# Mamba selective-scan block with a normalised MLP sandwich over 16 sequences

A Trainium2 kernel in raw Bass, and a series of changes to it. Each change is traced through the code, then its result is given.

The kernel walks 64 tiles of 256 tokens in a software pipeline: each engine runs its own `body` over 32 slots, with preparation, scan, post, MLP and store stages lagging one another by whole iterations. Two tiles form a chunk of 512 tokens, and one `half` of the scan stage handles 8 of the 16 state indices for 4 channel blocks `d`. ACT writes `decay` and Pool writes `inp` into a ring of 8 rows held as 4 pairs, and DVE scans a pair at a time into `h`, with column 0 of each pair's second row as a separator that restarts the recurrence. PE transposes `h` into `hT_bank`, DVE adds it into `acc` weighted by `c_tok`, and the end state goes to `state` for the next chunk. Semaphore counts such as `scan_done`, `inp_ready`, `hT_done` and `hid_used` order all of this.

## The inputs

The reference program's inputs, by name, type and shape:

~~~text
L0_attn_x: float32 [16, 1024, 256]
L0_attn_w_in: float32 [256, 1024]
L0_attn_conv_w: float32 [512, 1, 4]
L0_attn_conv_b: float32 [512]
L0_attn_w_xproj: float32 [512, 32]
L0_attn_w_dt: float32 [512, 512]
L0_attn_b_dt: float32 [512]
L0_attn_A_log: float32 [512, 16]
L0_attn_D: float32 [512]
L0_attn_w_out: float32 [512, 256]
L0_attn_ln_g: float32 [256]
L0_attn_ln_b: float32 [256]
L0_ffn_Win: float32 [256, 64]
L0_ffn_bin_: float32 [64]
L0_ffn_W1: float32 [64, 16]
L0_ffn_b1: float32 [64, 16]
L0_ffn_W2: float32 [64, 16]
L0_ffn_b2: float32 [64]
L0_ffn_Wout: float32 [64, 256]
L0_ffn_bout: float32 [256]
~~~

## The kernel

This version passes the check below. Parts that the changes do not touch are left out, as marked.

~~~python
from contextlib import ExitStack
import concourse.bass as bass
from concourse import mybir
F32 = mybir.dt.float32
ALU = mybir.AluOpType
ACT = mybir.ActivationFunctionType
P = 128
B, L, DM = 16, 1024, 256
DI, NS, TAPS = 512, 16, 4
KM, KD = DM // P, DI // P
TT, TC = 256, 512
SUB = TT // P
TILES = B * L // TT
HALF = 8
SLOTS = HALF * KD
M, INNER = 64, 16
HH = INNER // 2
EPS = 1e-5
EXP_CAP = 2.0 ** 60
RING = 8
PAIR = 2
HID = 4
ROWS = 4
DT_AT = (0, 1, 4, 5, 6, 7, 8, 9, 10, 11, 11, 12, 12, 13, 14, 14)
BC_AT = (2, 2, 3, 3)
XH_AT = (15, 15, 16, 16, 18, 19, 20, 21)
CONV_AT = (20, 20, 21, 22, 22, 23, 23, 24, 24, 25, 26, 26, 27, 28, 28, 29)
Z_AT = (25, 27, 29, 30)
PROJ_AT = (15, 16, 17, 17, 18, 18, 19, 19)
UNROLL = 3
LAG_B, LAG_SCAN, LAG_POST, LAG_FFN, LAG_STORE = 1, 3, 5, 6, 7
def at(slots, s):
    return [j for j, slot in enumerate(slots) if slot == s]
def bass_mamba_mlp_sandwich(nc, x, w_in, conv_w, conv_b, w_xproj, w_dt, b_dt, A_log, D, w_out,
                            ln_g, ln_b, Win, bin_, W1, b1, W2, b2, Wout, bout, out):
    with ExitStack() as ctx:
        def sb(name, *shape):
            return ctx.enter_context(nc.sbuf_tensor(name, list(shape), F32))
        def sem(name):
            return ctx.enter_context(nc.semaphore(name))
        b_rows = nc.dram_tensor("b_rows", [TILES, NS, TT], F32).ap()
        gates = nc.dram_tensor("gates", [TILES, P, SUB * DI], F32).ap()
# ... lines 43 to 79 left out
        xbD = sb("xbD", P, KD, TT)
        gate_w = sb("gate_w", P, SUB, DI)
        bc_rows = sb("bc_rows", 2 * NS, TT)
        e_sb = sb("e_sb", P, 2, TT)
        dt_sb = sb("dt_sb", P, 2, KD, TC)
        u_sb = sb("u_sb", P, 2, KD, TC)
        c_tok = sb("c_tok", P, 3 * NS, 2 * SUB)
        acc = sb("acc", P, 4 * SUB, DI)
        b_bc = sb("b_bc", P, ROWS, TC)
        decay = sb("decay", P, RING // PAIR, PAIR, 1 + TC)
        inp = sb("inp", P, RING // PAIR, PAIR, 1 + TC)
        h = sb("h", P, 2, KD, 1 + TC)
        state = sb("state", P, 2, NS, KD)
        gate_r = sb("gate_r", P, SUB, DI)
        xr = sb("xr", P, SUB, DM)
        yg = sb("yg", P, SUB, DI)
        ygT = sb("ygT", P, SUB, KD, P)
        xm = sb("xm", P, SUB, DM)
        r_sb = sb("r_sb", P, SUB, DM)
        r_stats = sb("r_stats", P, SUB, 6)
        r_mv = sb("r_mv", P, SUB, 2)
        r_std = sb("r_std", P, 2, SUB)
        rn = sb("rn", P, SUB, DM)
        x1 = sb("x1", P, 2, SUB, DM)
        x1_stats = sb("x1_stats", P, SUB, 6)
        x1_mv = sb("x1_mv", P, SUB, 2)
        x1_std = sb("x1_std", P, 2, SUB)
        x1n = sb("x1n", P, SUB, DM)
        x1nT = sb("x1nT", P, KM, TT)
        hid = sb("hid", P, HID, TT)
        gT = sb("gT", M + 1, TT)
        f_stats = sb("f_stats", P, SUB, 6)
        f_mv = sb("f_mv", P, SUB, 2)
        f_std = sb("f_std", P, 2, SUB)
        f_shift = sb("f_shift", P, SUB)
        fo = sb("fo", P, SUB, DM)
        x2 = sb("x2", P, SUB, DM)
        def bank(name):
            return ctx.enter_context(nc.psum_tensor(name, [P, 512], F32))
# ... lines 119 to 164 left out
        dt_ready = sem("dt_ready")
        u_ready = sem("u_ready")
        xbD_ready = sem("xbD_ready")
        xbDT_done = sem("xbDT_done")
        acc_init = sem("acc_init")
        b_bc_in = [sem(f"b_bc_in{i}") for i in range(ROWS)]
        decay_ready = sem("decay_ready")
        inp_ready = sem("inp_ready")
        scan_done = sem("scan_done")
        first_ready = sem("first_ready")
        state_saved = sem("state_saved")
        hT_done = sem("hT_done")
        acc_done = sem("acc_done")
        gate_in = sem("gate_in")
        xr_in = sem("xr_in")
        yg_ready = sem("yg_ready")
        ygT_done = sem("ygT_done")
        ygT_ready = sem("ygT_ready")
        proj_done = sem("proj_done")
# ... lines 184 to 202 left out
        out_stored = sem("out_stored")
        def wait(eng, s, value):
            if not isinstance(value, int) or value > 0:
                eng.wait_ge(s, value)
        def take_waits(pool):
            pool.sem_inc(waits_taken, 1)
        x_tiles = x.rearrange("b (t s p) m -> (b t) p s m", p=P, s=SUB)
# ... lines 210 to 214 left out
        def over_iterations(eng, body):
            for lo, hi in zip(edges, edges[1:]):
                stages = {
                    "next_x": lo + 1 < TILES,
                    "prep_a": 0 <= lo < TILES,
                    "prep_b": LAG_B <= lo < TILES + LAG_B,
                    "scan": LAG_SCAN <= lo < TILES + LAG_SCAN,
                    "before": LAG_SCAN < lo < TILES + LAG_SCAN,
                    "drain": lo == TILES + LAG_SCAN,
                    "post": LAG_POST <= lo < TILES + LAG_POST,
                    "ffn": LAG_FFN <= lo < TILES + LAG_FFN,
                    "store": LAG_STORE <= lo,
                }
                peeled = (hi - lo) % UNROLL
                for it in range(lo, lo + peeled):
                    body(it, stages)
                if hi - lo > peeled:
                    with eng.Fori(0, (hi - lo) // UNROLL) as group:
                        for u in range(UNROLL):
                            body(group * UNROLL + (lo + peeled + u), stages)
        def adds(s, stages, i, before):
            return (stages["scan"] and (i > 0 or stages["before"])) or (stages["drain"] and i == 0)
        block = ctx.enter_context(nc.Block())
        @block.sync
        def _(sp):
            n_w = 0
            for dst, src in (
                (w_in_sb[:, :, :], w_in.rearrange("(k p) n -> p k n", p=P)),
                (w_dt_sb[:, :, :], w_dt.rearrange("(k p) n -> p k n", p=P)),
# ... lines 244 to 265 left out
            assert n_w == N_WEIGHTS
            def body(it, st):
                tile_x, tile_a, tile_b, half = it + 1, it, it - LAG_B, it - LAG_SCAN
                tile_p, tile_f, tile_o = it - LAG_POST, it - LAG_FFN, it - LAG_STORE
                for s in range(SLOTS):
                    i = s // KD
                    if st["next_x"] and s == 12:
                        wait(sp, xn_ready, tile_x)
                        sp.dma_start(xt[:, :, :], x_tiles[tile_x]).then_inc(x_in, 16)
                    if st["scan"] and s % KD == 0:
                        n, chunk = (half * HALF + i) % NS, half // 2
                        wait(sp, inp_ready, half * SLOTS + (i - ROWS + 1) * KD)
                        if i == 0:
                            wait(sp, b_stored, chunk * 32 + 32)
                        rows = b_rows.rearrange("(c t) n k -> c n t k", t=2)[chunk, n]
                        sp.dma_start(b_bc[:, i % ROWS, :].rearrange("p (t k) -> p t k", t=2),
                                     rows.unsqueeze(0).broadcast_to([P, 2, TT])).then_inc(b_bc_in[i % ROWS], 16)
                    if st["post"] and s == 0:
                        wait(sp, gate_stored, tile_p * 16 + 16)
                        wait(sp, yg_ready, tile_p)
                        sp.dma_start(gate_r[:, :, :].rearrange("p s d -> p (s d)"), gates[tile_p]).then_inc(gate_in, 16)
                    if st["post"] and s == 12:
                        wait(sp, x1_ready, tile_p)
                        sp.dma_start(xr[:, :, :], x_tiles[tile_p]).then_inc(xr_in, 16)
                    if st["store"] and s == 14:
                        wait(sp, x2_ready, tile_o + 1)
                        sp.dma_start(out_tiles[tile_o], x2[:, :, :]).then_inc(out_stored, 16)
                    if st["prep_b"] and s == 15:
                        wait(sp, gate_ready, tile_b + 1)
                        sp.dma_start(gates[tile_b], gate_w[:, :, :].rearrange("p s d -> p (s d)")).then_inc(gate_stored, 16)
                    if st["prep_b"] and s == 20:
                        wait(sp, bc_rows_ready, tile_b + 1)
                        sp.dma_start(b_rows[tile_b], bc_rows[0:NS, :]).then_inc(b_stored, 16)
            over_iterations(sp, body)
            sp.wait_ge(out_stored, TILES * 16)
            sp.wait_ge(gate_stored, TILES * 16)
            sp.wait_ge(b_stored, TILES * 16)
        @block.gpsimd
        def _(pool):
            pool.memset(ident[:, :], 0.0)
            pool.memset(ident2[:, :], 0.0)
            pool.memset(minus_half[:, :], -0.5)
            pool.memset(decay[:, :, 1, 0:1], 0.0)
            pool.memset(tails[:, 0, :, :], 0.0)
            pool.memset(state[:, 0, :, :], 0.0).then_inc(const_pool, 1)
            pool.wait_ge(const_pool, 1)
            pool.affine_select(out=ident[:, :], in_=ident[:, :], compare_op=ALU.not_equal, fill=1.0,
                               base=0, pattern=[[-1, P]], channel_multiplier=1)
            pool.affine_select(out=ident2[:, :], in_=ident2[:, :], compare_op=ALU.not_equal, fill=1.0,
                               base=0, pattern=[[-1, M]], channel_multiplier=1).then_inc(const_pool, 1)
            pool.wait_ge(const_pool, 2)
            pool.affine_select(out=ident2[:, :], in_=ident2[:, :], compare_op=ALU.not_equal, fill=1.0,
                               base=-M, pattern=[[-1, M]], channel_multiplier=1).then_inc(const_pool, 1)
            def body(it, st):
                tile_x, tile_a, tile_b, half = it + 1, it, it - LAG_B, it - LAG_SCAN
                tile_p, tile_f, tile_o = it - LAG_POST, it - LAG_FFN, it - LAG_STORE
                for s in range(SLOTS):
                    i, d = s // KD, s % KD
                    if st["store"] and s == 3:
                        pool.wait_ge(fo_ready, tile_o + 1)
                        wait(pool, out_stored, 16 * tile_o)
                        take_waits(pool)
                        pool.tensor_tensor(x2[:, :, :], x1[:, tile_o % 2, :, :], fo[:, :, :], ALU.add).then_inc(x2_ready, 1)
                    if st["next_x"] and s == 12:
                        pool.wait_ge(x_step, tile_x + 1)
                        v = x_norm[:, tile_x % 8, 2:6]
                        take_waits(pool)
                        pool.tensor_tensor(v, v, minus_half[:, :], ALU.pow).then_inc(x_rstd, 1)
                    if st["prep_a"] and s == 15:
                        wait(pool, conv_done, tile_a)
                        wait(pool, tail_saved, tile_a)
                        take_waits(pool)
                        pool.tensor_copy(xraw[:, :, 0:TAPS - 1], tails[:, tile_a % 4, :, :]).then_inc(head_ready, 1)
                    if st["prep_a"] and s == 27:
                        pool.wait_ge(xraw_ready, 2 * tile_a + 2)
                        pool.wait_ge(head_ready, tile_a + 1)
                        take_waits(pool)
                        pool.tensor_copy(tails[:, tile_a % 4 + 1, :, :], xraw[:, :, TT:TT + TAPS - 1]).then_inc(tail_saved, 1)
                    if st["prep_b"] and s in (18, 23):
# ... lines 345 to 347 left out
                        if q == 0:
                            if st["scan"]:
                                wait(pool, inp_ready, (tile_b - 2) // 2 * (2 * SLOTS))
                        t0 = (tile_b % 2) * TT
                        take_waits(pool)
                        pool.tensor_tensor(u_sb[:, tile_b // 2 % 2, 2 * q:2 * q + 2, bass.ds(t0, TT)],
                                           dt_sb[:, tile_b // 2 % 2, 2 * q:2 * q + 2, bass.ds(t0, TT)],
                                           xb[:, 2 * q:2 * q + 2, :], ALU.mult).then_inc(u_ready, 1)
                    if st["post"] and s == 10:
                        pool.wait_ge(gate_in, 16 * tile_p + 16)
                        pool.wait_ge(acc_done, ((tile_p // 2) * NS + NS - 1) * 4 + (tile_p % 2) * SUB + SUB)
                        wait(pool, ygT_done, 2 * tile_p)
                        take_waits(pool)
                        pool.tensor_tensor(yg[:, :, :], acc[:, bass.ds((tile_p % 4) * SUB, SUB), :],
                                           gate_r[:, :, :], ALU.mult).then_inc(yg_ready, 1)
                    if st["post"] and s == 26:
                        pool.wait_ge(r_step, 2 * tile_p + 2)
                        pool.tensor_tensor(r_std[:, 1, :], r_std[:, 0, :], minus_half[:, 0:SUB], ALU.pow).then_inc(r_rstd, 1)
                    if st["post"] and s == 28:
                        pool.wait_ge(rn_ready, tile_p + 1)
                        pool.wait_ge(xr_in, 16 * tile_p + 16)
                        wait(pool, x2_ready, tile_p - 1)
                        take_waits(pool)
                        pool.tensor_tensor(x1[:, tile_p % 2, :, :], xr[:, :, :], rn[:, :, :], ALU.add).then_inc(x1_ready, 1)
                    if st["post"] and s == 31:
                        pool.wait_ge(x1_step, tile_p + 1)
                        pool.tensor_tensor(x1_std[:, 1, :], x1_std[:, 0, :], minus_half[:, 0:SUB], ALU.pow).then_inc(x1_rstd, 1)
                    if st["ffn"] and s == 21:
                        pool.wait_ge(f_step, tile_f + 1)
                        pool.tensor_tensor(f_std[:, 1, :], f_std[:, 0, :], minus_half[:, 0:SUB], ALU.pow).then_inc(f_rstd, 1)
                    if st["scan"]:
                        chunk = half // 2
                        if d == 0:
                            pool.wait_ge(b_bc_in[i % ROWS], (half * (HALF // ROWS) + i // ROWS) * 16 + 16)
                        if s == 0:
                            pool.wait_ge(u_ready, chunk * 4 + 4)
                        if s % PAIR == 0:
                            wait(pool, scan_done, half * SLOTS + s - RING + PAIR)
                            take_waits(pool)
                            pool.tensor_tensor(inp[:, s // PAIR % (RING // PAIR), :, 1:], u_sb[:, chunk % 2, d:d + PAIR, :],
                                               b_bc[:, i % ROWS, :].unsqueeze(1).broadcast_to([P, PAIR, TC]),
                                               ALU.mult).then_inc(inp_ready, PAIR)
            over_iterations(pool, body)
        @block.scalar
        def _(act):
            act.wait_ge(weights_in, 16 * N_WEIGHTS)
            act.activation(a_exp[:, :, :].rearrange("p n k -> p k n"), a_log_sb[:, :, :], ACT.Exp).then_inc(const_act, 1)
            act.wait_ge(const_dve, 1)
            def body(it, st):
                tile_x, tile_a, tile_b, half = it + 1, it, it - LAG_B, it - LAG_SCAN
                tile_p, tile_f, tile_o = it - LAG_POST, it - LAG_FFN, it - LAG_STORE
                for s in range(SLOTS):
                    i, d = s // KD, s % KD
                    if st["scan"]:
                        chunk = half // 2
                        if s == 0:
                            act.wait_ge(dt_ready, chunk * 4 + 4)
                        pair = s // PAIR % (RING // PAIR)
                        if s % PAIR == 0:
                            wait(act, scan_done, half * SLOTS + s - RING + PAIR)
                        else:
                            wait(act, state_saved, half * HALF + i + 1 - NS)
                            act.activation(inp[:, pair, 1, 0:1], state[:, chunk % 2, (half * HALF + i) % NS, d:d + 1],
                                           ACT.Copy).then_inc(first_ready, 1)
                        act.activation(decay[:, pair, s % PAIR, 1:], dt_sb[:, chunk % 2, d, :], ACT.Exp,
                                       scale=a_neg[:, (half * HALF + i) % NS, d:d + 1]).then_inc(decay_ready, 1)
                    if st["prep_b"] and s in (14, 19):
                        q = (s == 19)
                        act.wait_ge(dt_mm, 2 * tile_b + 1 + q)
                        wait(act, dt_ready, 2 * tile_b + q)
                        bnk = (lo_bank, hi_bank)[q]
                        for k in range(2):
                            a = act.activation(e_sb[:, k, :], bnk[:, k * TT:(k + 1) * TT], ACT.Exp,
                                               bias=b_dt_sb[:, 2 * q + k:2 * q + k + 1])
                        a.then_inc(e_ready, 1)
# ... lines 423 to 432 left out
                    if st["prep_b"] and s in (13, 15):
# ... lines 434 to 437 left out
                        act.activation(acc[:, bass.ds((tile_b % 4) * SUB + q, 1), :].rearrange("p o d -> p (o d)"),
                                       (mix0, mix1)[q][:, :], ACT.Copy).then_inc(acc_init, 1)
                    if st["next_x"] and s == 17:
                        act.wait_ge(x_shifted, tile_x + 1)
# ... lines 442 to 477 left out
                    if st["ffn"] and s == 2:
                        act.wait_ge(x1T_done, tile_f + 1)
                        act.activation(x1nT[:, :, :], post_bank[:, :].rearrange("p (k t) -> p k t", k=KM),
                                       ACT.Copy).then_inc(x1nT_ready, 1)
                    if st["prep_b"] and s == 8:
                        act.wait_ge(bc_done, tile_b + 1)
                        wait(act, b_stored, 16 * tile_b)
                        wait(act, cT_done, tile_b)
                        act.activation(bc_rows[:, :], mix0[0:2 * NS, 0:TT], ACT.Copy).then_inc(bc_rows_ready, 1)
                    if st["prep_b"] and s == 10:
                        act.wait_ge(cT_done, tile_b + 1)
                        if st["scan"]:
                            wait(act, acc_done, (tile_b - 4) // 2 * (NS * 4))
                        act.activation(c_tok[:, bass.ds((tile_b // 2 % 3) * NS, NS), bass.ds((tile_b % 2) * SUB, SUB)]
                                       .rearrange("p n s -> p s n"),
                                       mix0[:, 0:SUB * 2 * NS].rearrange("p (s n) -> p s n", s=SUB)[:, :, NS:2 * NS],
                                       ACT.Copy).then_inc(c_ready, 1)
                    if st["post"] and s in (16, 18):
                        q = (s == 18)
                        act.wait_ge(ygT_done, 2 * tile_p + 1 + q)
                        wait(act, proj_done, tile_p)
                        act.activation(ygT[:, q, :, :], post_bank[:, :].rearrange("p (k t) -> p k t", k=KD),
                                       ACT.Copy).then_inc(ygT_ready, 1)
                    if st["post"] and s == 23:
                        act.wait_ge(xr_in, 16 * tile_p + 16)
# ... lines 503 to 506 left out
                    if st["post"] and s == 28:
                        act.wait_ge(r_shifted, tile_p + 1)
                        wait(act, x1_ready, tile_p)
                        for q in range(SUB):
                            a = act.activation(rn[:, q, :], r_sb[:, q, :], ACT.Identity, scale=r_std[:, 1, q:q + 1],
                                               bias=r_shift[:, q:q + 1])
                        a.then_inc(rn_ready, 1)
                    if st["ffn"] and 6 <= s < 6 + HH:
                        k = s - 6
                        if k == 0:
                            act.wait_ge(s_done, tile_f + 1)
                        wait(act, hid_used, HH * tile_f + max(k - HID + 1, 0))
                        act.activation(hid[:, k % HID, :], post_bank[:, 0:TT], ACT.Relu, scale=w1_sb[:, k:k + 1],
                                       bias=b1f[:, k:k + 1]).then_inc(hid_ready, 1)
                    if st["ffn"] and s == 15:
                        act.wait_ge(hid_used, HH * tile_f + HH)
                        wait(act, f_done, tile_f)
                        act.activation(gT[0:M, :], ffn_bank[0:M, 0:TT], ACT.Identity, bias=b2_sb[:, :]).then_inc(gT_ready, 1)
                    if st["ffn"] and s == 25:
                        act.wait_ge(f_shifted, tile_f + 1)
                        wait(act, x2_ready, tile_f)
                        for q in range(SUB):
                            a = act.activation(fo[:, q, :], ffn_bank[:, q * DM:(q + 1) * DM], ACT.Identity,
                                               scale=f_std[:, 1, q:q + 1], bias=f_shift[:, q:q + 1])
                        a.then_inc(fo_ready, 1)
            over_iterations(act, body)
        @block.tensor
        def _(pe):
# ... lines 535 to 537 left out
            def transpose_to(out_ap, in_ap):
                return pe.transpose(out_ap, in_ap, ident[:, :])
            def body(it, st):
                tile_x, tile_a, tile_b, half = it + 1, it, it - LAG_B, it - LAG_SCAN
                tile_p, tile_f, tile_o = it - LAG_POST, it - LAG_FFN, it - LAG_STORE
                for s in range(SLOTS):
                    i, d = s // KD, s % KD
                    if adds(s, st, i, None):
                        step = half * HALF + i - 1
                        idx = step * 4 + d
                        if d == 0:
                            pe.wait_ge(scan_done, (step + 1) * KD)
                        wait(pe, acc_done, idx - 1)
                        bnk = hT_bank[d % 2]
                        hb = (i - 1) % 2
                        for k in range(KD):
                            t = transpose_to(bnk[:, k * P:(k + 1) * P], h[:, hb, k, 1 + d * P:1 + (d + 1) * P])
                        t.then_inc(hT_done, 1)
                    if st["prep_b"]:
                        for j in at(DT_AT, s):
                            k, c = j // KD, j % KD
                            if j == 0:
                                pe.wait_ge(xb_ready, tile_b + 1)
                            m = pe.matmul((lo_bank, hi_bank)[k // 2][:, k % 2 * TT:k % 2 * TT + TT],
                                          w_dt_sb[:, c, k * P:(k + 1) * P], xb[:, c, :], start=(c == 0), stop=(c == KD - 1))
                            if k % 2 and c == KD - 1:
# ... lines 564 to 627 left out
                    if st["post"] and s in (11, 13):
                        q = (s == 13)
                        if q == 0:
                            pe.wait_ge(yg_ready, tile_p + 1)
                            wait(pe, hid_ready, HH * tile_p)
                        else:
                            pe.wait_ge(ygT_ready, 2 * tile_p + 1)
# ... lines 635 to 653 left out
                    if st["ffn"] and s in (1, 2):
                        c = s - 1
                        if c == 0:
                            pe.wait_ge(x1nT_ready, tile_f + 1)
                        m = pe.matmul(post_bank[:, 0:TT], win_sb[:, c, :], x1nT[:, c, :], start=(c == 0), stop=(c == KM - 1))
                        if c == KM - 1:
                            m.then_inc(s_done, 1)
                    if st["ffn"] and 3 <= s < 3 + HH:
                        k = s - 3
                        pe.wait_ge(hid_ready, HH * tile_f + k + 1)
                        if k == 0:
                            wait(pe, fo_ready, tile_f)
                        pe.matmul(ffn_bank[0:M, 0:TT], w2_diag[:, k, :], hid[:, k % HID, :], start=(k == 0),
                                  stop=(k == HH - 1)).then_inc(hid_used, 1)
                    if st["ffn"] and s in (13, 14):
                        q = s - 13
                        if q == 0:
                            pe.wait_ge(gT_ready, tile_f + 1)
                        m = pe.matmul(ffn_bank[:, q * DM:(q + 1) * DM], gT[:, q * P:(q + 1) * P], wout_sb[:, :],
                                      start=True, stop=True)
                        if q:
                            m.then_inc(f_done, 1)
            over_iterations(pe, body)
        @block.vector
        def _(dve):
            dve.wait_ge(weights_in, 16 * N_WEIGHTS)
            dve.wait_ge(const_act, 1)
            dve.tensor_scalar(a_neg[:, :, :], a_exp[:, :, :], -1.0, None, ALU.mult).then_inc(const_dve, 1)
            dve.wait_ge(const_pool, 3)
            for k in range(KD):
# ... lines 684 to 690 left out
            def body(it, st):
                tile_x, tile_a, tile_b, half = it + 1, it, it - LAG_B, it - LAG_SCAN
                tile_p, tile_f, tile_o = it - LAG_POST, it - LAG_FFN, it - LAG_STORE
                for s in range(SLOTS):
# ... lines 695 to 700 left out
                    if st["ffn"] and s == 16:
                        dve.wait_ge(f_done, tile_f + 1)
                        for q in range(SUB):
                            o = dve.bn_stats(f_stats[:, q, :], ffn_bank[:, q * DM:(q + 1) * DM])
# ... lines 705 to 710 left out
                    if st["post"] and s == 26:
                        dve.wait_ge(x1_ready, tile_p + 1)
                        for q in range(SUB):
                            o = dve.bn_stats(x1_stats[:, q, :], x1[:, tile_p % 2, q, :])
                        o.then_inc(x1_stats_done, 1)
                    if st["scan"]:
                        slot = half * SLOTS + s
                        chunk = half // 2
                        hb = i % 2
                        if d == PAIR - 1:
                            wait(dve, hT_done, (half * HALF + i - 1) * 4)
                            if i == 0:
                                wait(dve, state_saved, half * HALF - HALF)
                        if s % PAIR == PAIR - 1:
                            dve.wait_ge(decay_ready, slot + 1)
                            dve.wait_ge(first_ready, (slot + 1) // PAIR)
                            dve.wait_ge(inp_ready, slot + 1)
                            pair = s // PAIR % (RING // PAIR)
                            dve.tensor_tensor_scan(h[:, hb, d - 1:d + 1, :].rearrange("p k t -> p (k t)")[:, 1:],
                                                   decay[:, pair, :, :].rearrange("p k t -> p (k t)")[:, 1:],
                                                   inp[:, pair, :, :].rearrange("p k t -> p (k t)")[:, 1:],
                                                   state[:, chunk % 2, (half * HALF + i) % NS, d - 1:d],
                                                   ALU.mult, ALU.add).then_inc(scan_done, PAIR)
                    if st["next_x"] and s == 5:
                        dve.wait_ge(x_stats_done, tile_x + 1)
                        dve.sem_inc(dve_waits_taken, 1)
                        for q in range(SUB):
                            o = dve.bn_aggr(x_mv[:, q, :], x_stats[:, q, :])
                        o.then_inc(x_mv_done, 1)
                    if st["ffn"] and s == 16:
                        dve.wait_ge(f_stats_done, tile_f + 1)
                        dve.sem_inc(dve_waits_taken, 1)
                        for q in range(SUB):
# ... lines 744 to 757 left out
                    if st["scan"] and (s > KD or st["before"]) or st["drain"] and s <= KD:
# ... lines 759 to 761 left out
                        dve.wait_ge(hT_done, idx + 1)
                        if KD < s <= 2 * KD:
                            dve.wait_ge(acc_init, (half // 2) * 4 + 4)
                        wait(dve, acc_done, idx - 3)
                        y = acc[:, bass.ds((step // NS % 2) * 4 + da, 1), :].rearrange("p o d -> p (o d)")
                        dve.scalar_tensor_tensor(y, hT_bank[da % 2][:, :], c_tok[:, step % (3 * NS), da:da + 1], y,
                                                 ALU.mult, ALU.add).then_inc(acc_done, 1)
                    if st["scan"] and d == KD - 1:
                        dve.wait_ge(scan_done, half * SLOTS + s + 1)
                        dve.tensor_scalar(state[:, 1, (half * HALF + i) % NS, :], h[:, hb, :, TC], 1.0, None, ALU.mult).then_inc(state_saved, 1)
                    if st["next_x"] and s == 5:
                        dve.wait_ge(x_mv_done, tile_x + 1)
                        slot8 = tile_x % 8
                        dve.tensor_scalar(x_norm[:, slot8, 0:2], x_mv[:, :, 0], -1.0, None, ALU.mult)
                        dve.tensor_scalar(x_norm[:, slot8, 2:4], x_mv[:, :, 1], EPS, None, ALU.add)
                        dve.tensor_scalar(x_norm[:, slot8, 4:6], x_mv[:, :, 1], 1.0 + EPS, EPS * EPS, ALU.mult, ALU.add)\
                           .then_inc(x_step, 1)
                    if st["next_x"] and s == 9:
                        dve.wait_ge(x_rstd, tile_x + 1)
                        wait(dve, xn_ready, tile_x)
                        dve.tensor_tensor(x_shift[:, :], x_norm[:, tile_x % 8, 0:2], x_norm[:, tile_x % 8, 4:6], ALU.mult)\
                           .then_inc(x_shifted, 1)
                    if st["prep_b"] and s in (11, 16):
                        q = (s == 16)
                        dve.wait_ge(e_ready, 2 * tile_b + 1 + q)
                        dve.tensor_scalar(e_sb[:, :, :], e_sb[:, :, :], EXP_CAP, None, ALU.min).then_inc(e_capped, 1)
                    if st["prep_b"] and s in (13, 18):
                        q = (s == 18)
                        dve.wait_ge(l_ready, 2 * tile_b + 1 + q)
                        if q == 0:
                            if st["scan"]:
                                wait(dve, decay_ready, (tile_b - 2) // 2 * (2 * SLOTS))
                        bnk = (lo_bank, hi_bank)[q]
                        for k in range(2):
# ... lines 796 to 808 left out
                    if st["post"] and s == 21:
                        dve.wait_ge(r_mv_done, tile_p + 1)
                        dve.tensor_scalar(r_std[:, 0, :], r_mv[:, :, 1], EPS, None, ALU.add).then_inc(r_step, 1)
                    if st["post"] and s == 23:
                        dve.wait_ge(r_rstd, tile_p + 1)
# ... lines 814 to 816 left out
                    if st["post"] and s == 26:
                        dve.wait_ge(x1_mv_done, tile_p + 1)
                        dve.tensor_scalar(x1_std[:, 0, :], x1_mv[:, :, 1], EPS, None, ALU.add).then_inc(x1_step, 1)
                    if st["post"] and s == 28:
                        dve.wait_ge(x1_rstd, tile_p + 1)
# ... lines 822 to 826 left out
                    if st["ffn"] and s == 16:
                        dve.wait_ge(f_mv_done, tile_f + 1)
                        dve.tensor_scalar(f_std[:, 0, :], f_mv[:, :, 1], EPS, None, ALU.add).then_inc(f_step, 1)
                    if st["ffn"] and s == 19:
                        dve.wait_ge(f_rstd, tile_f + 1)
                        wait(dve, fo_ready, tile_f)
                        dve.scalar_tensor_tensor(f_shift[:, :], f_mv[:, :, 0], -1.0, f_std[:, 1, :], ALU.mult, ALU.mult)\
                           .then_inc(f_shifted, 1)
            over_iterations(dve, body)
N_WEIGHTS = 24
_INS = ["x", "w_in", "conv_w", "conv_b", "w_xproj", "w_dt", "b_dt", "A_log", "D", "w_out", "ln_g", "ln_b"]
_FFN = ["Win", "bin_", "W1", "b1", "W2", "b2", "Wout", "bout"]
def kernel(**inputs):
# ... lines 840 to 845 left out
    for name in ["L0_attn_" + n for n in _INS] + ["L0_ffn_" + n for n in _FFN]:
        a = _np.ascontiguousarray(inputs[name])
        arrays[f"in_{name}_dram"] = a
        args.append(nc.dram_tensor(f"in_{name}_dram", a.shape, _mybir.dt.from_np(a.dtype), kind="ExternalInput").ap())
    shape = inputs["L0_attn_x"].shape
    args.append(nc.dram_tensor("out_0_dram", shape, _mybir.dt.float32, kind="ExternalOutput").ap())
# ... lines 852 to 855 left out
~~~

## The check

Each version is built for the chip and then run in the instruction-level simulator with its race detector on. The run must end, and the outputs must be finite and agree with the reference within bounds. A version can fail by a data race (a PSUM bank conflict among them), a semaphore race, a deadlock, NaN or inf, wrong values, a read of memory that it has not written, or a refusal by the build. The simulator fills memory that was never written with NaN and refuses most reads of bytes that still belong to an earlier tile.

## Change 1, to the kernel above

~~~diff
--- before.py
+++ after.py
@@ -18,7 +18,6 @@
 EPS = 1e-5
 EXP_CAP = 2.0 ** 60
 RING = 8
-PAIR = 2
 HID = 4
 ROWS = 4
 DT_AT = (0, 1, 4, 5, 6, 7, 8, 9, 10, 11, 11, 12, 12, 13, 14, 14)
@@ -86,9 +85,9 @@
         c_tok = sb("c_tok", P, 3 * NS, 2 * SUB)
         acc = sb("acc", P, 4 * SUB, DI)
         b_bc = sb("b_bc", P, ROWS, TC)
-        decay = sb("decay", P, RING // PAIR, PAIR, 1 + TC)
-        inp = sb("inp", P, RING // PAIR, PAIR, 1 + TC)
-        h = sb("h", P, 2, KD, 1 + TC)
+        decay = sb("decay", P, RING, TC)
+        inp = sb("inp", P, RING, TC)
+        h = sb("h", P, 2, KD, TC)
         state = sb("state", P, 2, NS, KD)
         gate_r = sb("gate_r", P, SUB, DI)
         xr = sb("xr", P, SUB, DM)
@@ -305,7 +304,6 @@
             pool.memset(ident[:, :], 0.0)
             pool.memset(ident2[:, :], 0.0)
             pool.memset(minus_half[:, :], -0.5)
-            pool.memset(decay[:, :, 1, 0:1], 0.0)
             pool.memset(tails[:, 0, :, :], 0.0)
             pool.memset(state[:, 0, :, :], 0.0).then_inc(const_pool, 1)
             pool.wait_ge(const_pool, 1)
@@ -381,12 +379,10 @@
                             pool.wait_ge(b_bc_in[i % ROWS], (half * (HALF // ROWS) + i // ROWS) * 16 + 16)
                         if s == 0:
                             pool.wait_ge(u_ready, chunk * 4 + 4)
-                        if s % PAIR == 0:
-                            wait(pool, scan_done, half * SLOTS + s - RING + PAIR)
-                            take_waits(pool)
-                            pool.tensor_tensor(inp[:, s // PAIR % (RING // PAIR), :, 1:], u_sb[:, chunk % 2, d:d + PAIR, :],
-                                               b_bc[:, i % ROWS, :].unsqueeze(1).broadcast_to([P, PAIR, TC]),
-                                               ALU.mult).then_inc(inp_ready, PAIR)
+                        wait(pool, scan_done, half * SLOTS + s - RING + 1)
+                        take_waits(pool)
+                        pool.tensor_tensor(inp[:, s % RING, :], u_sb[:, chunk % 2, d, :], b_bc[:, i % ROWS, :],
+                                           ALU.mult).then_inc(inp_ready, 1)
             over_iterations(pool, body)
         @block.scalar
         def _(act):
@@ -402,14 +398,8 @@
                         chunk = half // 2
                         if s == 0:
                             act.wait_ge(dt_ready, chunk * 4 + 4)
-                        pair = s // PAIR % (RING // PAIR)
-                        if s % PAIR == 0:
-                            wait(act, scan_done, half * SLOTS + s - RING + PAIR)
-                        else:
-                            wait(act, state_saved, half * HALF + i + 1 - NS)
-                            act.activation(inp[:, pair, 1, 0:1], state[:, chunk % 2, (half * HALF + i) % NS, d:d + 1],
-                                           ACT.Copy).then_inc(first_ready, 1)
-                        act.activation(decay[:, pair, s % PAIR, 1:], dt_sb[:, chunk % 2, d, :], ACT.Exp,
+                        wait(act, scan_done, half * SLOTS + s - RING + 1)
+                        act.activation(decay[:, s % RING, :], dt_sb[:, chunk % 2, d, :], ACT.Exp,
                                        scale=a_neg[:, (half * HALF + i) % NS, d:d + 1]).then_inc(decay_ready, 1)
                     if st["prep_b"] and s in (14, 19):
                         q = (s == 19)
@@ -551,7 +541,7 @@
                         bnk = hT_bank[d % 2]
                         hb = (i - 1) % 2
                         for k in range(KD):
-                            t = transpose_to(bnk[:, k * P:(k + 1) * P], h[:, hb, k, 1 + d * P:1 + (d + 1) * P])
+                            t = transpose_to(bnk[:, k * P:(k + 1) * P], h[:, hb, k, d * P:(d + 1) * P])
                         t.then_inc(hT_done, 1)
                     if st["prep_b"]:
                         for j in at(DT_AT, s):
@@ -717,20 +707,15 @@
                         slot = half * SLOTS + s
                         chunk = half // 2
                         hb = i % 2
-                        if d == PAIR - 1:
+                        if d == 0:
                             wait(dve, hT_done, (half * HALF + i - 1) * 4)
                             if i == 0:
                                 wait(dve, state_saved, half * HALF - HALF)
-                        if s % PAIR == PAIR - 1:
-                            dve.wait_ge(decay_ready, slot + 1)
-                            dve.wait_ge(first_ready, (slot + 1) // PAIR)
-                            dve.wait_ge(inp_ready, slot + 1)
-                            pair = s // PAIR % (RING // PAIR)
-                            dve.tensor_tensor_scan(h[:, hb, d - 1:d + 1, :].rearrange("p k t -> p (k t)")[:, 1:],
-                                                   decay[:, pair, :, :].rearrange("p k t -> p (k t)")[:, 1:],
-                                                   inp[:, pair, :, :].rearrange("p k t -> p (k t)")[:, 1:],
-                                                   state[:, chunk % 2, (half * HALF + i) % NS, d - 1:d],
-                                                   ALU.mult, ALU.add).then_inc(scan_done, PAIR)
+                        dve.wait_ge(decay_ready, slot + 1)
+                        dve.wait_ge(inp_ready, slot + 1)
+                        dve.tensor_tensor_scan(h[:, hb, d, :], decay[:, s % RING, :], inp[:, s % RING, :],
+                                               state[:, chunk % 2, (half * HALF + i) % NS, d:d + 1],
+                                               ALU.mult, ALU.add).then_inc(scan_done, 1)
                     if st["next_x"] and s == 5:
                         dve.wait_ge(x_stats_done, tile_x + 1)
                         dve.sem_inc(dve_waits_taken, 1)
@@ -768,7 +753,7 @@
                                                  ALU.mult, ALU.add).then_inc(acc_done, 1)
                     if st["scan"] and d == KD - 1:
                         dve.wait_ge(scan_done, half * SLOTS + s + 1)
-                        dve.tensor_scalar(state[:, 1, (half * HALF + i) % NS, :], h[:, hb, :, TC], 1.0, None, ALU.mult).then_inc(state_saved, 1)
+                        dve.tensor_scalar(state[:, 1, (half * HALF + i) % NS, :], h[:, hb, :, TC - 1], 1.0, None, ALU.mult).then_inc(state_saved, 1)
                     if st["next_x"] and s == 5:
                         dve.wait_ge(x_mv_done, tile_x + 1)
                         slot8 = tile_x % 8
~~~

The change replaces each scan over a pair of `d` rows by one scan per row, dropping the extra column, its memset and the `first_ready` copies. Two things are to be checked: whether each scan's read of `state` is ordered after the save it needs by the waits that remain, and whether the new `scan_done` thresholds free a slot of `decay` and `inp` only after its scan has finished.

The scan of step σ = `half * HALF + i` reads `state[:, chunk % 2, ...]`. Even chunks read row 0, which Pool zeroed before DVE passed `const_pool` at 3. Odd chunks read row 1, saved at step σ−16. At i = 0, d = 0 DVE waits for `half * HALF - HALF` saves, one per step, hence every step below 8·(half−1). Step σ−16 is 8·(half−2)+i with i ≤ 7, so it is covered. The next save to that entry, step σ's own, waits on `scan_done` for all four scans of its step.

Row g = 32·half + s uses ring slot g mod 8, last used by row g−8. ACT and Pool wait for `scan_done` ≥ g−7, which is scans 0 to g−8 at one increment each. Scan g waits for g+1 on `decay_ready` and `inp_ready`, each raised once per row; the producers' ring wait needs only scan g−8, so the ring forms no circle. A half still adds 32 to each count, as PE's and SP's thresholds require.

`h` now holds token t in column t, and both the transposes and the `TC - 1` save follow. The `hT_done` wait at d = 0 covers step σ−2, the previous user of that `hb`.

Verdict: it passes the check.

Result: the version passed the check.

## Change 2, to the kernel above

~~~diff
--- before.py
+++ after.py
@@ -305,7 +305,6 @@
             pool.memset(ident[:, :], 0.0)
             pool.memset(ident2[:, :], 0.0)
             pool.memset(minus_half[:, :], -0.5)
-            pool.memset(decay[:, :, 1, 0:1], 0.0)
             pool.memset(tails[:, 0, :, :], 0.0)
             pool.memset(state[:, 0, :, :], 0.0).then_inc(const_pool, 1)
             pool.wait_ge(const_pool, 1)
~~~

The change removes the Pool memset that sets column 0 of the second row of every `decay` pair to zero at the start. Two things are to be checked: whether the waits on `const_pool` still count the increments that remain, and whether every element of `decay` that `tensor_tensor_scan` reads is written, with the value that separates the two rows of a pair.

The first increment of `const_pool` hangs on the memset of `state`, the second on the first `affine_select` of `ident2`, and the third on the last one. None of them was attached to the removed line, so Pool's waits at 1 and 2 and DVE's `dve.wait_ge(const_pool, 3)` still count to 3.

A `decay` pair is two rows of 513 columns. ACT writes `decay[:, pair, s % PAIR, 1:]`, columns 1 to 512 of each row. The scan reads the pair flattened and cut with `[:, 1:]`: 512 elements of row 0, then row 1's column 0, then 512 more elements of row 1. That middle element had the memset as its only printed writer, and it had to be 0 so that the recurrence forgets row 0 and starts from `inp[:, pair, 1, 0:1]`.

At half 0, s = 1, `decay_ready` reaches 2, `first_ready` 1 and `inp_ready` 2, so every wait passes. The first `tensor_tensor_scan` then reads pair 0 with that one element unwritten. On a chip leftover bytes would multiply row 0's end state into row 1.

Verdict: it reads memory that it has not written, or goes out of bounds.

Result: the version read memory that it had not written, or went out of bounds.

~~~text
RuntimeError: Attempt to read data for sbuf tensor decay (id: 52) accessed memory that's partially uninitialized
~~~

## Change 3, on top of change 1

This one passes the check and is taken as given; later changes start from it.

~~~diff
--- before.py
+++ after.py
@@ -170,7 +170,6 @@
         decay_ready = sem("decay_ready")
         inp_ready = sem("inp_ready")
         scan_done = sem("scan_done")
-        first_ready = sem("first_ready")
         state_saved = sem("state_saved")
         hT_done = sem("hT_done")
         acc_done = sem("acc_done")
~~~

## Change 4, on top of change 3

~~~diff
--- before.py
+++ after.py
@@ -504,8 +504,8 @@
                         k = s - 6
                         if k == 0:
                             act.wait_ge(s_done, tile_f + 1)
-                        wait(act, hid_used, HH * tile_f + max(k - HID + 1, 0))
-                        act.activation(hid[:, k % HID, :], post_bank[:, 0:TT], ACT.Relu, scale=w1_sb[:, k:k + 1],
+                        wait(act, hid_used, HH * tile_f + max(k - 1, 0))
+                        act.activation(hid[:, k % 2, :], post_bank[:, 0:TT], ACT.Relu, scale=w1_sb[:, k:k + 1],
                                        bias=b1f[:, k:k + 1]).then_inc(hid_ready, 1)
                     if st["ffn"] and s == 15:
                         act.wait_ge(hid_used, HH * tile_f + HH)
~~~

The change makes the ACT Relu write `hid` at index `k % 2` and wait on `hid_used` for `max(k - 1, 0)` matmuls of the tile. Two things are to be checked: whether the new `hid_used` threshold protects a slot of `hid` until its matmul has read it, and whether the matmul for each `k` reads the slot of `hid` that the Relu for that `k` wrote.

Relu k now writes `hid[:, k % 2, :]`, whose previous content came from Relu k−2. The wait asks for `HH * tile_f + max(k - 1, 0)` matmuls, which for k ≥ 2 includes matmul k−2 of this tile. For k = 0 and 1 it asks for 8·`tile_f`, every matmul of earlier tiles. Each matmul increments `hid_used` once, so no slot is overwritten before the matmul numbered k−2 has finished.

The matmul on PE still reads `hid[:, k % HID, :]` with `HID = 4`, and `hid` still has four slots. For k = 0 and 1 both sides name slots 0 and 1. For k = 2 the Relu writes slot 0 while the matmul reads slot 2; for k = 3 they name slots 1 and 3. The Relu is the only printed writer of `hid`, so no printed line fills slots 2 and 3.

In the first MLP tile, `tile_f` = 0, Relu 2 raises `hid_ready` to 3, and PE's wait for `HH * tile_f + k + 1` = 3 passes. Matmul 2 then reads slot 2 of `hid`, which nothing has written. A chip would sum leftover bytes into `ffn_bank` there.

Verdict: it reads memory that it has not written, or goes out of bounds.

Result: the version read memory that it had not written, or went out of bounds.

~~~text
RuntimeError: Attempt to read data for sbuf tensor hid (id: 72) accessed memory that's uninitialized
~~~
